# A change to a kernel

A Trainium2 kernel in raw Bass. Each change is traced through the code before it is run; then its result is given, and at the end why.

## The inputs

From the reference program:

~~~python
kernel_name = 'mk_hybrid_d1_jaxref_r8_d1f7bb'
~~~

The reference program's inputs, by name, type and shape:

~~~text
L0_attn_a_x: float32 [32, 256, 128]
L0_attn_a_Wq: float32 [128, 128]
L0_attn_a_bq: float32 [128]
L0_attn_a_Wk: float32 [128, 128]
L0_attn_a_bk: float32 [128]
L0_attn_a_Wv: float32 [64, 128]
L0_attn_a_bv: float32 [64]
L0_attn_a_Wqv: float32 [512, 128]
L0_attn_a_bqv: float32 [512]
L0_attn_a_Ws: float32 [1, 40]
L0_attn_a_bs: float32 [1]
L0_attn_a_Wf: float32 [128, 128]
L0_attn_a_bf: float32 [128]
L0_attn_a_Wr1: float32 [256, 128]
L0_attn_a_br1: float32 [256]
L0_attn_a_Wr2: float32 [128, 256]
L0_attn_a_br2: float32 [128]
L0_attn_a_g1: float32 [128]
L0_attn_a_b1: float32 [128]
L0_attn_a_g2: float32 [128]
L0_attn_a_b2: float32 [128]
L0_attn_b_W_q: float32 [128, 128]
L0_attn_b_W_k: float32 [128, 128]
L0_attn_b_W_v: float32 [128, 128]
L0_attn_b_W_o: float32 [128, 128]
L0_attn_b_beta_param: float32 [16]
L0_ffn_W1: float32 [8, 512, 128]
L0_ffn_b1: float32 [8, 512]
L0_ffn_W2: float32 [8, 128, 512]
L0_ffn_b2: float32 [8, 128]
~~~

## The kernel

This version passes the check below. Parts that the changes do not touch are left out, as marked.

~~~python
import concourse.bass as bass
import concourse.mybir as mybir
from contextlib import ExitStack
F32 = mybir.dt.float32
BF16 = mybir.dt.bfloat16
ALU = mybir.AluOpType
ACT = mybir.ActivationFunctionType
AX = mybir.AxisListType
P = 128
NB, T = 32, 256
NT = T // P
H, HD, R, QK = 16, 8, 8, 32
# ... lines 13 to 24 left out
def active(j, u, lag, total=NB):
    return not isinstance(j, int) or 0 <= 2 * j + u - lag < total
# ... lines 27 to 45 left out
    def sb(name, shape, dt=F32):
        return ctx.enter_context(nc.sbuf_tensor(f"{prefix}_{name}", shape, dt))
# ... lines 48 to 50 left out
def attention_a(nc, d):
    ctx = ExitStack()
    with ctx:
        def sb(name, shape, dt=F32):
            return ctx.enter_context(nc.sbuf_tensor(name, shape, dt))
# ... lines 56 to 72 left out
        half = sb("a_half", [P, NT])
# ... lines 74 to 83 left out
        mv = sb("a_mv", [P, NT, 2])
# ... lines 85 to 113 left out
        bank = [ctx.enter_context(nc.psum_tensor(f"a_bank{i}", [P, 512], F32)) for i in range(8)]
# ... lines 115 to 134 left out
        norm_d = sem("a_norm_d")
        y_d = sem("a_y_d")
        z_d = sem("a_z_d")
# ... lines 138 to 165 left out
        SPLIT, NORM, MP, POST = 4, 6, 8, 9
        OFF, PVLAG = 13, 2
        S_AT = (0, 0, 1, 2, 2, 3, 4, 5, 6, 7, 8, 9, 10, 11, 12, 13)
        MT_AT = (10, 2)
        PIECES, STAGES, FOLDED = 4, 5, 8
        N_LOAD, N_LOAD_V = 4, 8
# ... lines 172 to 174 left out
        def _(sp):
            def load_weights():
                for dst, src in ((ident[:, :], d["ident"]), (cols[:, :], d["a_cols"]),
                                 (w_q[:, :], d["a_Wq"]), (w_k[:, :], d["a_Wk"])):
                    sp.dma_start(dst, src).then_inc(loaded, 16)
                for dst, src in ((vb_raw[:, 0, :], d["a_Wv_t"]), (vb_raw[:, 1, :], d["a_bv_b"]),
# ... lines 181 to 186 left out
                    sp.dma_start(dst, src).then_inc(loaded_v, 16)
# ... lines 188 to 203 left out
            def body(j, u):
# ... lines 205 to 226 left out
                if active(j, u, 0):
                    sp.wait_ge(split_d, (n + 1) * SPLIT)
# ... lines 229 to 261 left out
        def _(pool):
            pool.memset(half[:, :], -0.5).then_inc(half_d, 1)
            pool.wait_ge(half_d, 1)
            pool.wait_ge(loaded, N_LOAD * 16)
            eight = pick8[MROW:AROWS, :]
            one = lambda a: ident[MROW:AROWS, MROW + a * H // 2:MROW + (a + 1) * H // 2]
            pool.tensor_tensor(eight, one(0), one(1), ALU.add).then_inc(pick_d, 1)
            pool.wait_ge(pick_d, 1)
            pool.tensor_tensor(eight, eight, one(2), ALU.add).then_inc(pick_d, 1)
            pool.wait_ge(pick_d, 2)
            def spread(half_, b, o):
# ... lines 273 to 277 left out
                pool.tensor_scalar(q_st[o][MROW:AROWS, hs, :],
                                   mt[half_][MROW:AROWS, :].unsqueeze(1).broadcast_to([AROWS - MROW, H // 2, T]),
                                   1.0, 0.0, ALU.mult, ALU.add).then_inc(m_in[half_], 1)
                pool.wait_ge(m_in[half_], b + 1)
            def body(j, u):
# ... lines 283 to 286 left out
                if active(j, u, 0):
# ... lines 288 to 290 left out
                    def split(k, ins):
                        ins.then_inc(split_d, 1)
                        pool.wait_ge(split_d, n * SPLIT + k)
# ... lines 294 to 300 left out
                if active(j, u, -1):
                    pool.wait_ge(mv_d, (n + 2) * NT)
                    if not isinstance(j, int) or n >= 0:
                        pool.wait_ge(y_d, (n + 1) * NT)
                        pool.wait_ge(z_d, (n + 1) * NT)
                    def norm(k, ins):
                        ins.then_inc(norm_d, 1)
                        pool.wait_ge(norm_d, (n + 1) * NORM + k)
# ... lines 309 to 333 left out
                if isinstance(j, int) and 0 <= n < 2:
                    for half_ in range(2):
                        pool.tensor_scalar(k_st[i][MROW:AROWS, half_ * H // 2:(half_ + 1) * H // 2, :],
                                           eight.unsqueeze(2).broadcast_to([AROWS - MROW, H // 2, T]),
                                           1.0, 0.0, ALU.mult, ALU.add).then_inc(ones_d, 1)
# ... lines 339 to 341 left out
        def _(act):
            act.wait_ge(loaded, N_LOAD * 16)
            act.mul(b_qs[:, :], cols[:, 0:1], HD ** -0.5).then_inc(folded, 1)
            act.copy(ident16[:, :], ident[:, :]).then_inc(folded, 1)
            def values_weights():
# ... lines 347 to 351 left out
                act.mul(w_v[:, CQ:CQ + H], bank[0][:, 16:16 + H], QK ** -0.5).then_inc(folded, 1)
                act.copy(b_v[:, CC:CS], bank[0][:, 32:32 + R]).then_inc(folded, 1)
                act.activation(b_v[:, CQ:CQ + H], bank[0][:, 48:48 + H], ACT.Identity, scale=QK ** -0.5,
                               bias=cols[:, 4:5]).then_inc(folded, 1)
                act.copy(by_e(w_v[:, 0:RD]), by_r(vb_raw[:, 0, :])).then_inc(folded, 1)
                act.copy(by_e(b_v[:, 0:RD]), by_r(vb_raw[:, 1, :])).then_inc(folded, 1)
            def body(j, u):
                n = 2 * j + u
                i = u
                for s in range(H):
# ... lines 362 to 373 left out
                    if s == 2 and active(j, u, 0):
                        act.wait_ge(z_t, n + 1)
                        act.activation(xn[i][:, :], zv_ps[:, 0:T], ACT.Identity, scale=cols[:, 2:3],
                                       bias=cols[:, 3:4]).then_inc(xn_d, 1)
                    if s == 4 and active(j, u, 0):
                        act.wait_ge(qk_p, n + 1)
                        act.activation(qk[i][:, 0, :], qk_ps[:, 0:T], ACT.Identity, scale=HD ** -0.5,
                                       bias=b_qs[:, 0:1]).then_inc(qk_d, 1)
                        act.activation(qk[i][:, 1, :], qk_ps[:, T:2 * T], ACT.Identity,
                                       bias=cols[:, 1:2]).then_inc(qk_d, 1)
# ... lines 384 to 412 left out
                    if s >= H - NT and active(j, u, -1):
# ... lines 414 to 417 left out
                        act.activation(z[1 - i][:, t, :], y[1 - i][:, t, :], ACT.Copy, scale=r2[:, t:t + 1]
                                       ).then_inc(z_d, 1)
            pipeline(act, body, stages=STAGES, ahead=1)
        @block.tensor
        def _(pe):
            pe.wait_ge(loaded, N_LOAD * 16)
# ... lines 424 to 451 left out
            def body(j, u):
# ... lines 453 to 466 left out
                def shift(b, h, o, c):
# ... lines 468 to 492 left out
                for s in range(H):
# ... lines 494 to 499 left out
                    if s == 1 and active(j, u, 0):
                        if isinstance(j, int) and n in FOLD_AT:
                            pe.wait_ge(ffn_d, n)
                        pe.wait_ge(z_d, (n + 1) * NT)
# ... lines 504 to 508 left out
                    for half_ in range(2):
                        if s == MT_AT[half_] and active(j, u, half_ + 1):
                            b = n - half_ - 1
                            pe.wait_ge(mp_d, b * MP + 4 * (half_ + 1))
# ... lines 513 to 547 left out
        def _(dve):
# ... lines 549 to 557 left out
            def body(j, u):
# ... lines 559 to 561 left out
                def reduce_unit(w):
                    b = n - 1
                    dve.wait_ge(score, b * H + w + 1)
                    g, t = w // 2, w % 2
                    if w == 0 and later(2):
                        dve.wait_ge(mp_d, b * MP)
                    dve.tensor_reduce(nmax[:, t, 2 * g:2 * g + 2],
                                      s_ps[t][:, :].rearrange("p (h k) -> p h k", h=2), AX.X, ALU.max,
                                      negate=True).then_inc(maxed, 1)
                def split_max(half_, k):
# ... lines 572 to 574 left out
                    if k:
                        dve.wait_ge(mp_d, b * MP + 4 * half_ + k)
# ... lines 577 to 585 left out
                def moments(k):
                    t = k % NT
                    if k == 0:
                        dve.wait_ge(x_in, (n + 2) * 16)
                        if later(0):
                            dve.wait_ge(y_d, (n + 1) * NT)
                            dve.wait_ge(norm_d, (n + 1) * NORM)
                    if k < NT:
                        dve.bn_stats(stats[:, t, :], x[1 - i][:, t, :]).then_inc(stats_d, 1)
                    else:
                        dve.wait_ge(stats_d, (n + 1) * NT + t + 1)
                        apart(dve, spare)
                        dve.bn_aggr(mv[:, t, :], stats[:, t, :]).then_inc(mv_d, 1)
                def normed(t):
                    if t == 0:
                        dve.wait_ge(norm_d, (n + 2) * NORM)
                        if later(1):
                            dve.wait_ge(y_out, n * 16)
                            dve.wait_ge(z_d, n * NT)
                    dve.tensor_scalar(y[1 - i][:, t, :], x[1 - i][:, t, :], mv[:, t, 0:1], r1[:, t:t + 1],
                                      ALU.subtract, ALU.mult).then_inc(y_d, 1)
                def summed(t):
# ... lines 608 to 612 left out
                    dve.tensor_reduce(
                        ao[o][:, t, :].rearrange("p (h e) -> p h e", h=H),
                        prod[o][:, :, :].rearrange("p (h i) (e r) -> p i h e r", i=NT, r=R)[:, t],
                        AX.X, ALU.add).then_inc(ao_d, 1)
                def new_values():
# ... lines 618 to 624 left out
                    dve.tensor_tensor(vp[o][:, :, :], zv_ps[:, 0:NT * VC].rearrange("p (i c) -> p i c", i=NT),
                                      b_v[:, :].unsqueeze(1).broadcast_to([P, NT, VC]), ALU.add).then_inc(v_d, 1)
                def weigh(k, b, o):
# ... lines 628 to 637 left out
                    by_head = lambda a: a[:, :, :].rearrange("p (h i) r -> p h i r", i=NT)
# ... lines 639 to 695 left out
                if active(j, u, -1):
                    for t in range(NT):
                        normed(t)
# ... lines 699 to 703 left out
def dense(nc, d):
    ctx = ExitStack()
    with ctx:
        sb, sem = memory(nc, ctx, "b")
        NU, C = NB // 2, 2 * NT
# ... lines 709 to 715 left out
        half = sb("half", [P, C])
# ... lines 717 to 723 left out
        stats, mv = two("stats", [P, C, 6]), two("mv", [P, C, 2])
        var, rs = two("var", [P, C]), two("rs", [P, C])
        negm, shift = two("negm", [P, C]), two("shift", [P, C])
        bank = [ctx.enter_context(nc.psum_tensor(f"b_bank{i}", [P, 512], F32)) for i in range(8)]
# ... lines 728 to 741 left out
        norm_d = [sem(f"norm_d{i}") for i in range(2)]
        z_d = [sem(f"z_d{i}") for i in range(2)]
        zt_p, on_d = sem("zt_p"), sem("on_d")
# ... lines 745 to 748 left out
        N_LOAD, N_LATE, NORM = 4, 3, 4
# ... lines 750 to 753 left out
        later = lambda j, n, k: not isinstance(j, int) or n >= k
        flat = lambda a: a[:, :, :].rearrange("p c f -> p (c f)")
        block = ctx.enter_context(nc.Block())
        @block.sync
        def _(sp):
            def load_weights():
                for dst, src in ((ident[:, :], d["ident"]), (w_f[:, :], d["a_Wf_t"]), (b_f[:, :], d["a_bf_b"]),
                                 (cols[:, :], d["b_cols"])):
                    sp.dma_start(dst, src).then_inc(loaded, 16)
                for dst, src in ((w_r1[:, :, :].rearrange("p a f -> p (a f)"), d["a_Wr1_t"]),
                                 (w_r2[:, :, :], d["a_Wr2_t"].rearrange("(a p) f -> p a f", p=P)),
                                 (b_r2[:, :], d["a_br2_b"])):
                    sp.dma_start(dst, src).then_inc(loaded_late, 16)
# ... lines 767 to 808 left out
        def _(pool):
            pool.memset(half[:, :], -0.5).then_inc(half_d, 1)
            pool.wait_ge(half_d, 1)
            pool.wait_ge(loaded, N_LOAD * 16)
            def norm(k, n):
                pool.wait_ge(mv_d[k], (n + 1) * C)
                apart(pool, spare)
                pool.tensor_scalar(var[k][:, :], mv[k][:, :, 1], EPS, 1.0, ALU.add, ALU.mult).then_inc(norm_d[k], 1)
                pool.tensor_scalar(negm[k][:, :], mv[k][:, :, 0], -1.0, 1.0, ALU.mult, ALU.mult
                                   ).then_inc(norm_d[k], 1)
                pool.wait_ge(norm_d[k], NORM * n + 2)
                pool.tensor_tensor(rs[k][:, :], var[k][:, :], half[:, :], ALU.pow).then_inc(norm_d[k], 1)
                pool.wait_ge(norm_d[k], NORM * n + 3)
                pool.tensor_tensor(shift[k][:, :], negm[k][:, :], rs[k][:, :], ALU.mult).then_inc(norm_d[k], 1)
            rows = lambda a: a[:, :].unsqueeze(1).broadcast_to([P, C, P])
            def body(j, u):
                n, i = 2 * j + u, u
                if has(j, u, 0):
# ... lines 827 to 829 left out
                    pool.tensor_tensor(yb[i][:, :, :], y[i][:, :, :], rows(b_f), ALU.add).then_inc(yb_d, 1)
                if has(j, u, 2):
                    if later(j, n, 3):
                        pool.wait_ge(z_d[1], (n - 2) * C)
# ... lines 834 to 838 left out
                    pool.tensor_tensor(xb[i][:, :, :], x1[i][:, :, :],
                                       wc[i][:, 1, :].unsqueeze(1).broadcast_to([P, C, P]), ALU.add
                                       ).then_inc(xb_d, 1)
                if has(j, u, 0):
                    if isinstance(j, int) and n == 0:
                        pool.wait_ge(loaded_late, N_LATE * 16)
# ... lines 845 to 847 left out
                    pool.tensor_tensor(xr[i][:, :, :], x[i][:, :, :], rows(b_r2), ALU.add).then_inc(xr_d, 1)
                    if later(j, n, 1):
                        pool.wait_ge(z_d[0], n * C)
# ... lines 851 to 853 left out
                    pool.tensor_tensor(xr[i][:, :, :], xr[i][:, :, :], r[i][:, :, :], ALU.add).then_inc(xr_d, 1)
            pipeline(pool, body, NU, 4, ahead=1)
        @block.scalar
        def _(act):
            act.wait_ge(loaded, N_LOAD * 16)
            def normed(k, n, src, dst):
                act.wait_ge(norm_d[k], NORM * (n + 1))
                for c in range(C):
                    act.activation(dst[:, c, :], src[:, c, :], ACT.Identity, scale=rs[k][:, c:c + 1],
                                   bias=shift[k][:, c:c + 1]).then_inc(z_d[k], 1)
            def body(j, u):
# ... lines 865 to 870 left out
                if has(j, u, 1):
                    if later(j, n, 3):
                        act.wait_ge(zt_p, n - 2)
                    normed(0, n - 1, r[1 - i], z[1 - i])
                    act.wait_ge(zt_p, n)
                    if later(j, n, 3):
                        act.wait_ge(h_p, 2 * (n - 2))
                    act.activation(on[1 - i][:, :], zt_ps[:, :], ACT.Identity, scale=cols[:, 2:3], bias=cols[:, 3:4]
                                   ).then_inc(on_d, 1)
                if has(j, u, 2):
                    if later(j, n, 4):
                        act.wait_ge(z1t_p, n - 3)
                    normed(1, n - 2, x1[i], z1[i])
                if has(j, u, 1):
                    if later(j, n, 3):
                        act.wait_ge(f_p, n - 2)
                    for c in range(2):
                        act.wait_ge(h_p, 2 * (n - 1) + c + 1)
                        act.activation(hid[1 - i][:, c, :], h_ps[c][:, :], ACT.Relu, bias=cols[:, c:c + 1]
# ... lines 890 to 897 left out
        def _(pe):
            pe.wait_ge(loaded, N_LOAD * 16)
            def turn(dst, src):
                for c in range(C):
                    mm = pe.transpose(dst[:, c * P:(c + 1) * P], src[:, c, :], ident[:, :])
                return mm
            def body(j, u):
# ... lines 905 to 919 left out
                if has(j, u, 1):
                    pe.wait_ge(z_d[0], n * C)
                    if later(j, n, 2):
                        pe.wait_ge(on_d, n - 1)
                    turn(zt_ps, z[1 - i]).then_inc(zt_p, 1)
# ... lines 925 to 932 left out
                if has(j, u, 1):
                    pe.wait_ge(on_d, n)
                    if isinstance(j, int) and n == 1:
                        pe.wait_ge(loaded_late, N_LATE * 16)
# ... lines 937 to 941 left out
                if has(j, u, 2):
                    pe.wait_ge(z_d[1], (n - 1) * C)
# ... lines 944 to 957 left out
        def _(dve):
            def moments(k, n, src):
                for c in range(C):
                    dve.bn_stats(stats[k][:, c, :], src[:, c, :]).then_inc(stat_d[k], 1)
                for c in range(C):
                    dve.wait_ge(stat_d[k], n * C + c + 1)
                    apart(dve, spare)
                    dve.bn_aggr(mv[k][:, c, :], stats[k][:, c, :]).then_inc(mv_d[k], 1)
            def body(j, u):
                n, i = 2 * j + u, u
                if has(j, u, 2):
                    dve.wait_ge(f_p, n - 1)
                    dve.wait_ge(xr_d, 2 * (n - 1))
                    if later(j, n, 4):
                        dve.wait_ge(xb_d, n - 3)
                        dve.wait_ge(z_d[1], (n - 3) * C)
                    dve.tensor_tensor(flat(x1[i]), f_ps[:, :], flat(xr[i]), ALU.add).then_inc(x1_d, 1)
                    dve.wait_ge(x1_d, n - 1)
                    if later(j, n, 3):
                        dve.wait_ge(norm_d[1], NORM * (n - 2))
                    moments(1, n - 2, x1[i])
                if has(j, u, 3):
# ... lines 980 to 983 left out
                    dve.tensor_tensor(flat(x2[1 - i]), g_ps[:, :], flat(xb[1 - i]), ALU.add).then_inc(x2_d, 1)
                if has(j, u, 0):
                    dve.wait_ge(r_p, n + 1)
                    dve.wait_ge(yb_d, n + 1)
                    if later(j, n, 2):
                        dve.wait_ge(xr_d, 2 * (n - 1))
                        dve.wait_ge(z_d[0], (n - 1) * C)
                    dve.tensor_tensor(flat(r[i]), r_ps[:, :], flat(yb[i]), ALU.add).then_inc(r_d, 1)
                    dve.wait_ge(r_d, n + 1)
                    if later(j, n, 1):
                        dve.wait_ge(norm_d[0], NORM * n)
                    moments(0, n, r[i])
            pipeline(dve, body, NU, 4, ahead=1)
def attention_b(nc, d):
    ctx = ExitStack()
    with ctx:
        sb, sem = memory(nc, ctx, "c")
        SEG = 64
        NS = T // SEG
        HV = H * HD
        MW = HV + H
        VP = 2 * 2 * (HD + 1)
        WIN = 96
        VW = VP * (H // 2 - 1) + WIN
        BROWS = SEG + NPART * H // 2
        ST = 8
        S_AT = (1, 2, 4, 5)
# ... lines 1011 to 1017 left out
        pick, late = sb("pick", [BROWS, H // 4, 2, SEG], BF16), two("late", [BROWS, T], BF16)
        pick8 = sb("pick8", [P, H // 2])
        causal32 = sb("causal32", [P, P + SEG])
        diag = sb("diag", [P, MW])
        beta = sb("beta", [P, 4])
        bexp = sb("bexp", [P, 1])
        half = sb("half", [P, NT])
        wc = two("wc", [P, 2, P])
        x = two("x", [P, NT, P])
# ... lines 1027 to 1032 stand in the diff
        q_st, k_st = two("q_st", [P, H, T], BF16), two("k_st", [P, H, T], BF16)
        pos, neg, nexp = (sb(a, [P, 2, T]) for a in ("pos", "neg", "nexp"))
        sg = two("sg", [P, NS, 2, SEG])
        skn = sb("skn", [P, NS - 1, P])
        uv = two("uv", [P, NS - 1, MW])
        mz, mzt = sb("mz", [P, MW]), sb("mzt", [P, MW])
        dn, dr = sb("dn", [P, NS - 1, H]), sb("dr", [P, NS - 1, H])
        am = two("am", [P, NS - 1, P])
        vs = sb("vs", [P, NS, P])
# ... lines 1042 to 1049 left out
        bank = [ctx.enter_context(nc.psum_tensor(f"c_bank{i}", [P, 512], F32)) for i in range(6)]
        ps_a, ps_b, ps_c, s_ps = *bank[0:3], bank[3:5]
        t_ps = bank[5][:, 0:T]
        o_ps = ctx.enter_context(nc.psum_tensor("c_o_bank", [P, NT, 512], F32))
        mt_ps = ps_a[SEG:BROWS, 0:T // 2].bitcast(BF16)
# ... lines 1055 to 1061 left out
        norm_d = [sem(f"norm_d{i}") for i in range(2)]
        z_d, zt_p, zt_d = sem("z_d"), sem("zt_p"), sem("zt_d")
        kq_p, kq_d = sem("kq_p"), sem("kq_d")
        pn_d, nexp_d, sg_d = sem("pn_d"), sem("nexp_d"), sem("sg_d")
# ... lines 1066 to 1070 left out
        sk_p, sk_d = sem("sk_p"), sem("sk_d")
# ... lines 1072 to 1074 left out
        read_d = sem("read_d")
        u_d = sem("u_d")
# ... lines 1077 to 1084 left out
        USES_A = [(at_d, 2, 3), (kq_d, 2, 0), (mt_d, 2, 1)]
# ... lines 1086 to 1091 left out
                return
            for m, (s, per, lag) in enumerate(uses):
                done = min(n - lag - (m >= k) + 1, NB)
                if done > 0:
                    eng.wait_ge(s, done * per)
        later = lambda j, b, k: not isinstance(j, int) or b >= k
        pairs = lambda a: a.rearrange("(j u) (i p) f -> j u p i f", u=2, p=P)
# ... lines 1099 to 1105 stand in the diff
                                                                        e=HD + 1)[:, :, :, p]
        def turn(s):
            return (1, s - OFF) if s >= OFF else (2, s + ST - OFF)
        def before(lag, g):
            return (lag, g - 1) if g else (lag + 1, ST - 1)
        block = ctx.enter_context(nc.Block())
        @block.sync
        def _(sp):
            def load_weights():
                for dst, src in ((ident[:, :], d["ident"]),
                                 (w_kq[:, :, :].rearrange("p a f -> p (a f)"), d["b_Wkq_t"]),
                                 (w_v[:, :], d["b_Wv_t"])):
                    sp.dma_start(dst, src).then_inc(loaded, 16)
                for dst, src in ((causal32[:, :], d["causal"]), (diag[:, :], d["diag"]), (w_o[:, :], d["b_Wo_t"]),
                                 (beta[:, 0:1], d["b_beta"])):
                    sp.dma_start(dst, src).then_inc(loaded_late, 16)
            def body(j, u):
                n, i = 2 * j + u, u
                if active(j, u, -2):
# ... lines 1125 to 1128 left out
                    if later(j, n, 0):
                        sp.wait_ge(z_d, (n + 1) * NT)
# ... lines 1131 to 1149 left out
                def stack(h2):
# ... lines 1151 to 1156 left out
                    for a in range(NPART):
                        sp.dma_start(k_st[i][a * NPART * HD:(a + 1) * NPART * HD, hs, :],
                                     right(parts_dram[i, 0:NPART], hs)).then_inc(stack_in[i][h2], 16)
                if active(j, u, 0):
                    sp.wait_ge(split_d, (n + 1) * SPLIT)
# ... lines 1162 to 1180 left out
        def _(pool):
# ... lines 1182 to 1184 left out
            def value_consts(i):
                const(3 + 7 * i, pool.memset(uv[i][:, :, :], 0.0))
                const(4 + 7 * i, pool.memset(uv[i][0:SEG, :, HV:MW], 1.0))
                const(5 + 7 * i, pool.memset(vb[i][:, :, :], 0.0))
                for t in range(NT):
                    for h2 in range(2):
                        const(6 + 7 * i + 2 * t + h2, pool.memset(value_part(vb[i], t, h2)[:, :, :, HD:], 1.0))
            const(1, pool.memset(half[:, :], -0.5))
            const(2, pool.memset(skn[:, :, :], 0.0))
            def norm(k, b):
# ... lines 1195 to 1200 stand in the diff
                n, i = 2 * j + u, u
                if active(j, u, 1):
                    b, o = n - 1, 1 - i
                    pool.wait_ge(vs_d, 2 * (b + 1))
                    if later(j, b, 2):
                        pool.wait_ge(pv, (b - 1) * ST)
                    apart(pool, spare)
                    for k in range(VD):
                        t, h2 = k // 2, k % 2
                        pool.tensor_scalar(value_part(vb[o], t, h2)[:, :, :, 0:HD],
                                           vs[h2 * SEG:(h2 + 1) * SEG, 2 * t:2 * t + 2, :].rearrange(
                                               "k s (g a e) -> k s g a e", a=2, e=HD)[:, :, :, h2],
                                           1.0, 0.0, ALU.mult, ALU.add).then_inc(v_d, 1)
                        pool.wait_ge(v_d, VD * b + k + 1)
                        apart(pool, spare)
                if active(j, u, 0):
                    pool.wait_ge(kq_d, (n + 1) * 2)
                    if later(j, n, 2):
                        pool.wait_ge(parts_out, (n - 1) * 16)
                    def split(k, ins):
                        ins.then_inc(split_d, 1)
                        pool.wait_ge(split_d, n * SPLIT + k)
                        apart(pool, spare)
                    apart(pool, spare)
                    split(1, pool.tensor_scalar(parts[i][:, :, 0, :], kq[i][:, :, :], 1.0, 0.0, ALU.mult, ALU.add))
                    split(2, pool.tensor_tensor(rest[:, :, :], kq[i][:, :, :], parts[i][:, :, 0, :], ALU.subtract))
                    split(3, pool.tensor_scalar(parts[i][:, :, 1, :], rest[:, :, :], 1.0, 0.0, ALU.mult, ALU.add))
                    split(4, pool.tensor_tensor(parts[i][:, :, 2, :], rest[:, :, :], parts[i][:, :, 1, :],
                                                ALU.subtract))
# ... lines 1230 to 1234 left out
                if active(j, u, 0):
# ... lines 1236 to 1238 left out
                    pool.tensor_tensor(sg[i][:, :, :, :].rearrange("p s a t -> p a s t"),
                                       pos[:, :, :].rearrange("p a (s t) -> p a s t", s=NS),
                                       nexp[:, :, :].rearrange("p a (s t) -> p a s t", s=NS), ALU.add
                                       ).then_inc(sg_d, 1)
                if active(j, u, 3):
# ... lines 1244 to 1246 left out
                        pool.wait_ge(x4_d, b - 1)
                    pool.tensor_tensor(xb[1 - i][:, :, :], x3[1 - i][:, :, :],
                                       wc[1 - i][:, 1, :].unsqueeze(1).broadcast_to([P, NT, P]), ALU.add
                                       ).then_inc(xb_d, 1)
                if active(j, u, -1):
                    if later(j, n, 0):
# ... lines 1253 to 1259 stand in the diff
        def _(act):
            act.wait_ge(loaded, N_LOAD * 16)
            act.copy(ident16[:, :], ident[:, :]).then_inc(mask_d, 1)
            def masks():
                act.wait_ge(loaded_late, N_LATE * 16)
                act.copy(causal[:, :].rearrange("p (c f) -> p c f", c=4),
                         causal32[:, 0:P].unsqueeze(1).broadcast_to([P, 4, P])).then_inc(mask_d, 1)
                for k in range(2):
                    act.copy(late[k][0:SEG, :].rearrange("p (c f) -> p c f", c=NS),
                             causal32[0:SEG, P:].unsqueeze(1).broadcast_to([SEG, NS, SEG])).then_inc(mask_d, 1)
                act.copy(pick[0:SEG, :, :, :].rearrange("p g a k -> p (g a) k"),
                         ident[0:SEG, 0:SEG].unsqueeze(1).broadcast_to([SEG, H // 2, SEG])).then_inc(mask_d, 1)
                act.activation(bexp[:, :], beta[:, 0:1], ACT.Exp, scale=-1.0).then_inc(beta_d, 1)
            def body(j, u):
                n, i = 2 * j + u, u
                for s in range(ST):
# ... lines 1276 to 1279 left out
                        if g >= 4 or later(j, b, 1):
                            act.wait_ge(pv, b * ST + g - 3)
                        act.activation(prob[g % 4][:, :], t_ps, ACT.Exp).then_inc(exped, 1)
                    if s == 0 and active(j, u, 1):
                        b = n - 1
                        act.wait_ge(sk_p, b + 1)
                        if later(j, b, 1):
# ... lines 1287 to 1292 stand in the diff
                        if isinstance(b, int) and b == 0:
                            act.wait_ge(beta_d, 4)
                        if later(j, b, 1):
                            act.wait_ge(wo_p, b)
                        act.activation(at_b[:, :], ps_a[:, 0:T], ACT.Copy, scale=beta[:, 3:4]).then_inc(at_d, 1)
                    if s == 0 and active(j, u, 0):
                        act.wait_ge(zt_p, n + 1)
                        act.copy(zt[i][:, :, :, :], ps_b[:, 0:T].rearrange("p (s t) -> p s t", s=NS).unsqueeze(2)
                                 .broadcast_to([P, NS, 2, SEG])).then_inc(zt_d, 1)
                    if s == 1 and active(j, u, 0):
                        act.wait_ge(kq_p, n + 1)
                        act.copy(kq[i][:, 0, :], ps_a[:, 0:T]).then_inc(kq_d, 1)
                        act.mul(kq[i][:, 1, :], ps_a[:, T:2 * T], HD ** -0.5).then_inc(kq_d, 1)
                    if s == 3 and active(j, u, 0):
# ... lines 1307 to 1311 left out
                        act.copy(uv[i][0:SEG, :, 0:HV], ps_b[0:SEG, 0:(NS - 1) * P].rearrange("p (s f) -> p s f", f=P)
                                 ).then_inc(vs_d, 1)
                        if later(j, n, 1):
                            act.wait_ge(v_d, n * VD)
                        act.copy(vs[:, :, :].rearrange("p s f -> p (s f)"), ps_b[:, :]).then_inc(vs_d, 1)
                        act.wait_ge(pn_d, (n + 1) * 2)
                        if later(j, n, 1):
                            act.wait_ge(sg_d, n)
                        act.activation(nexp[:, :, :], neg[:, :, :], ACT.Exp).then_inc(nexp_d, 1)
                    for h2 in range(2):
                        if s == MT_AT[h2] and active(j, u, 1):
# ... lines 1323 to 1328 stand in the diff
                        act.copy(z4t[:, :], ps_b[:, 0:T]).then_inc(z4t_d, 1)
                if isinstance(j, int) and n == 0:
                    masks()
            pipeline(act, body, ahead=1)
        @block.tensor
        def _(pe):
            pe.wait_ge(loaded, N_LOAD * 16)
            def body(j, u):
                n, i = 2 * j + u, u
                o = 1 - i
                for s in range(ST):
                    lag, g = turn(s)
                    if active(j, u, lag):
# ... lines 1342 to 1350 left out
                        for c in range(NS):
                            cs = slice(c * SEG, (c + 1) * SEG)
                            for hh in range(2):
                                mm = pe.matmul(t_ps[hh * SEG:(hh + 1) * SEG, cs],
# ... lines 1355 to 1357 left out
                    if s in S_AT and active(j, u, 1):
                        b = n - 1
                        q = S_AT.index(s)
# ... lines 1361 to 1376 left out
                    if s == 0 and active(j, u, 1):
                        b = n - 1
                        pe.wait_ge(sg_d, b + 1)
                        if later(j, b, 1):
                            pe.wait_ge(read_d, b * 9)
                        apart(pe, spare)
                        for c in range(NS - 1):
                            mm = pe.transpose(ps_c[0:SEG, c * P:(c + 1) * P], sg[o][:, c, 0, :], ident[:, :])
                        mm.then_inc(sk_p, 1)
                    if s == 0 and active(j, u, 0):
                        pe.wait_ge(z_d, (n + 1) * NT)
# ... lines 1388 to 1390 left out
                        mm.then_inc(zt_p, 1)
                    lag, g = before(lag, g)
                    if active(j, u, lag):
                        b, st = n - lag, (i + lag) % 2
                        pe.wait_ge(exped, b * ST + g + 1)
                        if g == 0:
                            pe.wait_ge(v_d, (b + 1) * VD)
                            if later(j, b, 1):
                                pe.wait_ge(ad_d, b * AD)
# ... lines 1400 to 1404 left out
                    if s == 0 and active(j, u, 3):
                        b = n - 3
                        pe.wait_ge(ad_d, (b + 1) * AD)
                        pe.wait_ge(read_d, (b + 1) * 9)
                        free(pe, USES_A, 0, j, u)
                        for t in range(NT):
                            pe.transpose(ps_a[:, t * P:(t + 1) * P], ad[:, t, :], ident[:, :])
                        for c in range(NS - 1):
                            at = T + (c + 1) * SEG
                            mm = pe.transpose(ps_a[:, at:at + SEG], am[o][SEG:P, c, :], ident[SEG:P, SEG:P])
                        mm.then_inc(at_p, 1)
                    if s == 5 and active(j, u, 3):
                        b = n - 3
                        pe.wait_ge(z4_d, (b + 1) * NT)
                        free(pe, USES_B, 3, j, u)
                        for t in range(NT):
                            mm = pe.transpose(ps_b[:, t * P:(t + 1) * P], z4[:, t, :], ident[:, :])
                        mm.then_inc(z4_p, 1)
# ... lines 1423 to 1429 stand in the diff
                        pe.matmul(ps_c[:, 0:MW], skn[:, c, :], uv[o][:, c, :], start=True, stop=True
                                  ).then_inc(mem_p, 1)
# ... lines 1432 to 1438 stand in the diff
                        pe.wait_ge(at_d, 2 * (b + 1))
                        free(pe, USES_B, 1, j, u)
                        for t in range(NT):
                            mm = pe.matmul(ps_b[:, t * P:(t + 1) * P], at_b[:, t * P:(t + 1) * P], w_o[:, :],
                                           start=True, stop=True)
                        mm.then_inc(wo_p, 1)
                    if s == 1 and active(j, u, 0):
                        pe.wait_ge(zt_d, n + 1)
                        free(pe, USES_A, 1, j, u)
                        if later(j, n, 1):
                            pe.wait_ge(pn_d, n * 2)
                        pe.matmul(ps_a[:, 0:T], w_kq[:, 0, :], zt[i][:, :, 0, :], start=True, stop=True)
                        pe.matmul(ps_a[:, T:2 * T], w_kq[:, 1, :], zt[i][:, :, 0, :], start=True, stop=True
                                  ).then_inc(kq_p, 1)
                    if s == 3 and active(j, u, 0):
                        free(pe, USES_B, 2, j, u)
                        for c in range(NS):
# ... lines 1456 to 1459 left out
                    for h2 in range(2):
                        if s == MT_AT[h2] and active(j, u, 1):
                            b = n - 1
                            pe.wait_ge(mp_d, b * MP + 4 * (h2 + 1))
                            if h2:
                                pe.wait_ge(mt_d, 2 * b + 1)
                            else:
                                free(pe, USES_A, 2, j, u)
                                pe.wait_ge(pn_d, 2 * min(n + 1, NB) if isinstance(j, int) else 2 * (n + 1))
# ... lines 1469 to 1483 left out
        def _(dve):
            def stack_zeros(i):
                dve.memset(k_st[i][SEG:P, :, :].bitcast(F32), 0.0).then_inc(zeros_d[i], 1)
                dve.memset(q_st[i][SEG:P, :, :].bitcast(F32), 0.0).then_inc(zeros_d[i], 1)
            def picks():
                at = lambda a: ident[SEG:BROWS, SEG + a * H // 2:SEG + (a + 1) * H // 2]
                eight = pick8[SEG:BROWS, :]
                dve.tensor_tensor(eight, at(0), at(1), ALU.add).then_inc(pick_d, 1)
                dve.wait_ge(pick_d, 1)
                dve.tensor_tensor(eight, eight, at(2), ALU.add).then_inc(pick_d, 1)
                dve.wait_ge(pick_d, 2)
                dve.tensor_copy(pick[SEG:BROWS, :, :, :].rearrange("p g a k -> p (g a) k"),
                                eight.unsqueeze(2).broadcast_to([BROWS - SEG, H // 2, SEG])).then_inc(pick_d, 1)
            def mixing():
                dve.wait_ge(loaded_late, N_LATE * 16)
# ... lines 1499 to 1502 left out
                link0(2, dve.tensor_scalar(beta[:, 1:2], bexp[:, :], 1.0, None, ALU.add))
                link0(3, dve.reciprocal(beta[:, 2:3], beta[:, 1:2]))
                link0(4, dve.tensor_tensor(beta[:, 3:4], bexp[:, :], beta[:, 2:3], ALU.mult))
            def moments(k, b, src):
                for t in range(NT):
                    dve.bn_stats(stats[k][:, t, :], src[:, t, :]).then_inc(stat_d[k], 1)
                for t in range(NT):
                    dve.wait_ge(stat_d[k], b * NT + t + 1)
                    apart(dve, spare)
                    dve.bn_aggr(mv[k][:, t, :], stats[k][:, t, :]).then_inc(mv_d[k], 1)
            def normed(k, b, src, dst, done):
                dve.wait_ge(norm_d[k], 2 * (b + 1))
                for t in range(NT):
                    dve.tensor_scalar(dst[:, t, :], src[:, t, :], mv[k][:, t, 0:1], rs[k][:, t:t + 1],
                                      ALU.subtract, ALU.mult).then_inc(done, 1)
            def body(j, u):
                n, i = 2 * j + u, u
                o = 1 - i
                def split_max(h2, k):
# ... lines 1522 to 1524 left out
                    if k:
                        dve.wait_ge(mp_d, b * MP + 4 * h2 + k)
# ... lines 1527 to 1530 left out
                    step = (lambda: dve.tensor_copy(high, nmax[:, :, hs]),
                            lambda: dve.tensor_tensor(nrest[:, :, hs], nmax[:, :, hs], high, ALU.subtract),
                            lambda: dve.tensor_copy(mid, nrest[:, :, hs]),
                            lambda: dve.tensor_tensor(low, nrest[:, :, hs], mid, ALU.subtract))[k]
                    step().then_inc(mp_d, 1)
                def reduce_unit(q, t):
                    b = n - 1
                    w = 2 * q + t
                    dve.wait_ge(score, b * ST + w + 1)
                    if w == 0 and later(j, b, 1):
                        dve.wait_ge(mp_d, b * MP)
                    dve.tensor_reduce(nmax[:, t, 4 * q:4 * q + 4],
                                      s_ps[t][:, :].rearrange("p (h k) -> p h k", h=4), AX.X, ALU.max,
                                      negate=True).then_inc(maxed, 1)
                def remember(c, k):
                    b = n - 1
                    if k == 0:
# ... lines 1548 to 1550 left out
                        dve.tensor_tensor((mzt if c else mz)[:, :], ps_c[:, 0:MW], diag[:, :], ALU.mult
                                          ).then_inc(mz_d, 1)
                    elif c:
                        dve.wait_ge(mz_d, b * 5 + 2 * c)
                        dve.wait_ge(read_p, b * 3 + c)
                        dve.tensor_tensor(mz[:, :], mz[:, :], mzt[:, :], ALU.add).then_inc(mz_d, 1)
                def read(c, k):
                    b = n - 1
                    if k:
                        dve.wait_ge(read_d, b * 9 + 3 * c + k)
                    else:
                        dve.wait_ge(read_p, b * 3 + c + 1)
                        if c == 0 and later(j, b, 2):
# ... lines 1564 to 1579 stand in the diff
                    if s == 4 and active(j, u, 3):
                        b = n - 3
                        if later(j, b, 1):
                            dve.wait_ge(z4_p, b)
                        normed(1, b, x3[o], z4, z4_d)
                    if s == 3 and active(j, u, 1):
# ... lines 1586 to 1597 stand in the diff
                        dve.wait_ge(at_d, 2 * b + 1)
                        dve.scalar_tensor_tensor(at_b[:, SEG:T], ps_a[:, T + SEG:2 * T], beta[:, 2:3],
                                                 at_b[:, SEG:T], ALU.mult, ALU.add).then_inc(at_d, 1)
# ... lines 1601 to 1616 stand in the diff
                        dve.wait_ge(xt_in, (b + 1) * 16)
                        if later(j, b, 2):
                            dve.wait_ge(xb_d, b - 1)
                        dve.tensor_tensor(flat(x3[o]), ps_b[:, 0:T], flat(xt[o]), ALU.add).then_inc(x3_d, 1)
                        dve.wait_ge(x3_d, b + 1)
                        if later(j, b, 1):
# ... lines 1623 to 1629 stand in the diff
                        dve.tensor_scalar(flat(neg), ps_a[:, :], 0.0, None, ALU.min).then_inc(pn_d, 1)
                    if s == 6 and active(j, u, 3):
                        b = n - 3
                        dve.wait_ge(g_p, b + 1)
                        dve.wait_ge(xb_d, b + 1)
# ... lines 1635 to 1644 stand in the diff
                        if later(j, b, 1):
                            dve.wait_ge(at_p, b)
                        out = [o_ps[h2 * SEG:(h2 + 1) * SEG, :, 0:VP * H // 2].rearrange(
                            "q t (g s a e) -> q t g s a e", s=2, a=2, e=HD + 1)[:, :, :, h2] for h2 in range(2)]
                        by_pair = lambda a, h2: a[h2 * SEG:(h2 + 1) * SEG, :, :].rearrange(
                            "q t (g a) -> q t g a", a=2)
                        for h2 in range(2):
                            dve.reciprocal(by_pair(dinv, h2), out[h2][:, :, :, :, HD]).then_inc(ad_d, 1)
                        dve.wait_ge(ad_d, AD * b + 2)
                        for h2 in range(2):
                            for t in range(NT):
                                dve.tensor_tensor(
                                    ad[h2 * SEG:(h2 + 1) * SEG, t, :].rearrange("q (g a e) -> q g a e", a=2, e=HD),
                                    out[h2][:, t, :, :, 0:HD],
                                    by_pair(dinv, h2)[:, t].unsqueeze(3).broadcast_to([SEG, H // 2, 2, HD]),
                                    ALU.mult).then_inc(ad_d, 1)
# ... lines 1661 to 1669 left out
def laid_out(I):
# ... lines 1671 to 1674 left out
    on_rows = lambda v: np.broadcast_to(v, (P, v.shape[0]))
    dh = np.arange(P).reshape(H, HD).T.ravel()
    ws = a("Ws")[0]
    sel_qv = np.zeros((H, QK, H), np.float32)
    sel_v = np.zeros((R, HD, R), np.float32)
# ... lines 1680 to 1686 left out
    diag = np.concatenate([(t % H)[:, None] == (t // HD)[None], (t % H)[:, None] == np.arange(H)[None]], 1)
    out = {
        "x": a("x"),
        "a_Wq": a("Wq")[dh].T, "a_Wk": a("Wk")[dh].T, "a_Wv_t": a("Wv").T, "a_Wv": a("Wv"), "a_Wqv": a("Wqv"),
        "a_bv_b": on_rows(a("bv")), "a_bv_r": np.broadcast_to(a("bv")[:, None], (RD, P)),
        "a_bqv_b": np.broadcast_to(a("bqv")[:, None], (QK * H, P)),
        "a_sel_qv": sel_qv.reshape(QK * H, H), "a_sel_v": sel_v.reshape(RD, R),
        "a_cols": np.stack([a("bq")[dh], a("bk")[dh], a("g1"), a("b1"), np.broadcast_to(a("bs"), P)], 1),
# ... lines 1695 to 1700 left out
        "b_Wv_t": b("W_v").T, "b_Wo_t": b("W_o").T, "b_beta": np.repeat(b("beta_param"), HD)[:, None],
# ... lines 1702 to 1726 left out
~~~

## The check

Each version is built for the chip and then run in the instruction-level simulator with its race detector on. The run must end, and the outputs must be finite and agree with the reference within bounds. A version can fail by a data race, a semaphore race, a deadlock, NaN or inf, wrong values, a read of memory that it has not written, or a refusal by the build. The simulator fills memory that was never written with NaN and refuses most reads of bytes that still belong to an earlier tile. The race detector takes semaphore waits and drains, with what follows from them, as order. Queue order serves between TensorE's matmuls and transposes, except in the row-tile case below; on another engine it does not order a compute instruction's write after an earlier compute instruction's read, whatever the distance. It also counts as data races, when nothing orders them, two engines on one PSUM bank and 32-partition quadrant, reads included; two matmuls from different row tiles of one tiling mode into one bank and quadrant; and two Pool instructions in which different Q7 cores both read or both write the same 16 partitions, the cores being counted from each operand's start partition. A wait on an engine's compute instruction covers its earlier compute instructions. Most reads of SBUF or PSUM bytes last written under another tensor's name are refused, padding included.

## Change 1, to the kernel above

~~~diff
--- before.py
+++ after.py
@@ -1027,6 +1027,7 @@
         z, zt = two("z", [P, NT, P]), two("zt", [P, NS, 2, SEG])
         stats, mv = two("stats", [P, NT, 6]), two("mv", [P, NT, 2])
         var, rs = two("var", [P, NT]), two("rs", [P, NT])
+        negm, shift = sb("negm", [P, NT]), sb("shift", [P, NT])
         kq = two("kq", [P, 2, T])
         rest = sb("rest", [P, 2, T])
         parts = two("parts", [P, 2, NPART, T], BF16)
@@ -1099,7 +1100,8 @@
         x_dram, out_dram, wc_dram = pairs(d["x2"]), pairs(d["out"]), d["folded"]
         parts_dram = d["c_parts_dram"]
         flat = lambda a: a[:, :, :].rearrange("p c f -> p (c f)")
-        N_LOAD, N_LATE, SPLIT, MP, AD, VD = 3, 4, 4, 8, 6, 4
+        RD_AT = 2 * P
+        N_LOAD, N_LATE, SPLIT, MP, AD, VD, NORM = 3, 4, 4, 8, 6, 4, 4
         MT_AT = (3, 7)
         def value_part(a, t, p):
             return a[p * SEG:(p + 1) * SEG, t, 0:VP * H // 2].rearrange("k (g s a e) -> k s g a e", s=2, a=2,
@@ -1195,6 +1197,14 @@
                 pool.wait_ge(mv_d[k], (b + 1) * NT)
                 apart(pool, spare)
                 pool.tensor_scalar(var[k][:, :], mv[k][:, :, 1], EPS, 1.0, ALU.add, ALU.mult).then_inc(norm_d[k], 1)
+                if k == 0:
+                    pool.tensor_scalar(negm[:, :], mv[0][:, :, 0], -1.0, 1.0, ALU.mult, ALU.mult
+                                       ).then_inc(norm_d[0], 1)
+                    pool.wait_ge(norm_d[0], NORM * b + 2)
+                    pool.tensor_tensor(rs[0][:, :], var[0][:, :], half[:, :], ALU.pow).then_inc(norm_d[0], 1)
+                    pool.wait_ge(norm_d[0], NORM * b + 3)
+                    pool.tensor_tensor(shift[:, :], negm[:, :], rs[0][:, :], ALU.mult).then_inc(norm_d[0], 1)
+                    return
                 pool.wait_ge(norm_d[k], 2 * b + 1)
                 pool.tensor_tensor(rs[k][:, :], var[k][:, :], half[:, :], ALU.pow).then_inc(norm_d[k], 1)
             def body(j, u):
@@ -1253,7 +1263,7 @@
                         pool.wait_ge(z_d, (n + 1) * NT)
                     norm(0, n + 1)
                 if isinstance(j, int) and -1 <= n < 1:
-                    pool.wait_ge(norm_d[0], 2 * (n + 2))
+                    pool.wait_ge(norm_d[0], NORM * (n + 2))
                     value_consts(n + 1)
             pipeline(pool, body, ahead=1)
         @block.scalar
@@ -1287,6 +1297,8 @@
                             act.wait_ge(mem_p, b * 3)
                         act.copy(skn[0:SEG, :, :].rearrange("p s f -> p (s f)"),
                                  ps_c[0:SEG, 0:(NS - 1) * P]).then_inc(sk_d, 1)
+                        act.mul(skn[SEG:P, 1:NS - 1, :].rearrange("p s f -> p (s f)"),
+                                ps_c[0:SEG, P:(NS - 1) * P], -1.0).then_inc(sk_d, 1)
                     if s == 0 and active(j, u, 3):
                         b = n - 3
                         act.wait_ge(at_p, b + 1)
@@ -1323,6 +1335,13 @@
                             b = n - 1
                             act.wait_ge(mt_p, 2 * b + h2 + 1)
                             act.copy(late[h2][SEG:BROWS, :], mt_ps).then_inc(mt_d, 1)
+                    if s == 6 and active(j, u, -1):
+                        act.wait_ge(norm_d[0], NORM * (n + 2))
+                        if later(j, n, 1):
+                            act.wait_ge(zt_p, n)
+                        for t in range(NT):
+                            act.activation(z[1 - i][:, t, :], x[1 - i][:, t, :], ACT.Identity,
+                                           scale=rs[0][:, t:t + 1], bias=shift[:, t:t + 1]).then_inc(z_d, 1)
                     if s == 5 and active(j, u, 3):
                         b = n - 3
                         act.wait_ge(z4_p, b + 1)
@@ -1423,7 +1442,7 @@
                     if s in (1, 3, 5) and active(j, u, 1):
                         b, c = n - 1, s // 2
                         if c == 0:
-                            pe.wait_ge(sk_d, b + 1)
+                            pe.wait_ge(sk_d, 2 * (b + 1))
                             pe.wait_ge(vs_d, b + 1)
                         else:
                             pe.wait_ge(u_d, b * 2 + c)
@@ -1432,7 +1451,8 @@
                     if s in (2, 4, 6) and active(j, u, 1):
                         b, c = n - 1, s // 2 - 1
                         pe.wait_ge(mz_d, b * 5 + 2 * c + 1)
-                        pe.matmul(ps_c[:, 0:MW], sg[o][:, c + 1, :, :].rearrange("p a t -> p (a t)"), mz[:, :],
+                        pe.matmul(ps_c[:, RD_AT:RD_AT + MW], sg[o][:, c + 1, :, :].rearrange("p a t -> p (a t)"),
+                                  mz[:, :],
                                   start=True, stop=True).then_inc(read_p, 1)
                     if s == 2 and active(j, u, 3):
                         b = n - 3
@@ -1564,16 +1584,18 @@
                             dve.wait_ge(at_p, b - 1)
                     by_head = lambda a: a.rearrange("p (h e) -> p h e", h=H)
                     if k == 0:
-                        dve.tensor_scalar(dn[:, c, :], ps_c[:, HV:MW], 1e-6, None, ALU.add).then_inc(read_d, 1)
+                        dve.tensor_scalar(dn[:, c, :], ps_c[:, RD_AT + HV:RD_AT + MW], 1e-6, None, ALU.add).then_inc(read_d, 1)
                     elif k == 1:
                         dve.reciprocal(dr[:, c, :], dn[:, c, :]).then_inc(read_d, 1)
                     elif k == 2:
-                        dve.tensor_tensor(by_head(am[o][:, c, :]), by_head(ps_c[:, 0:HV]),
-                                          dr[:, c, :].unsqueeze(2).broadcast_to([P, H, HD]), ALU.mult
+                        if c < 2:
+                            dve.tensor_tensor(by_head(uv[o][SEG:P, c + 1, 0:HV]),
+                                              by_head(ps_c[0:SEG, RD_AT:RD_AT + HV]),
+                                              dr[0:SEG, c, :].unsqueeze(2).broadcast_to([SEG, H, HD]), ALU.mult
+                                              ).then_inc(u_d, 1)
+                        dve.tensor_tensor(by_head(am[o][SEG:P, c, :]), by_head(ps_c[SEG:P, RD_AT:RD_AT + HV]),
+                                          dr[SEG:P, c, :].unsqueeze(2).broadcast_to([SEG, H, HD]), ALU.mult
                                           ).then_inc(read_d, 1)
-                    elif c < 2:
-                        dve.tensor_tensor(uv[o][0:SEG, c + 1, 0:HV], uv[o][0:SEG, c + 1, 0:HV],
-                                          am[o][0:SEG, c, :], ALU.subtract).then_inc(u_d, 1)
                 if isinstance(j, int) and n == 0:
                     stack_zeros(0)
                 for s in range(ST):
@@ -1586,12 +1608,15 @@
                         for k in range(MP // 2):
                             split_max(0, k)
                     if s in S_AT and active(j, u, 1):
-                        for t in range(NT):
-                            reduce_unit(S_AT.index(s), t)
+                        reduce_unit(S_AT.index(s), 0)
+                        if s in (2, 4):
+                            for k in range(3):
+                                read(s // 2 - 1, k)
+                        reduce_unit(S_AT.index(s), 1)
                     if s == 0 and active(j, u, -1):
                         dve.wait_ge(x_in, (n + 2) * 16)
                         if later(j, n, 0):
-                            dve.wait_ge(norm_d[0], 2 * (n + 1))
+                            dve.wait_ge(norm_d[0], NORM * (n + 1))
                         moments(0, n + 1, x[o])
                     if s == 0 and active(j, u, 3):
                         b = n - 3
@@ -1601,16 +1626,11 @@
                     if s in (1, 3, 5) and active(j, u, 1):
                         for k in range(2):
                             remember(s // 2, k)
-                    if s == 4 and active(j, u, 1):
-                        for k in range(4):
-                            read(1, k)
                     if s == 6 and active(j, u, 1):
                         for k in range(4):
                             split_max(1, k)
-                            read(2, k)
-                    if s == 2 and active(j, u, 1):
-                        for k in range(4):
-                            read(0, k)
+                            if k < 3:
+                                read(2, k)
                     if s == 2 and active(j, u, 3):
                         b = n - 3
                         dve.wait_ge(wo_p, b + 1)
@@ -1623,7 +1643,7 @@
                             dve.wait_ge(norm_d[1], 2 * b)
                         moments(1, b, x3[o])
                     if s == 1 and active(j, u, 0):
-                        dve.wait_ge(kq_d, (n + 1) * 2)
+                        dve.wait_ge(kq_p, n + 1)
                         if later(j, n, 1):
                             dve.wait_ge(sg_d, n)
                         dve.tensor_scalar(flat(pos), ps_a[:, :], 0.0, None, ALU.max).then_inc(pn_d, 1)
@@ -1635,10 +1655,6 @@
                         if later(j, b, 2):
                             dve.wait_ge(x4_out, (b - 1) * 16)
                         dve.tensor_tensor(flat(x4[o]), ps_b[:, 0:T], flat(xb[o]), ALU.add).then_inc(x4_d, 1)
-                    if s == 7 and active(j, u, -1):
-                        if later(j, n, 1):
-                            dve.wait_ge(zt_p, n)
-                        normed(0, n + 1, x[o], z[o], z_d)
                     if s == 7 and active(j, u, 2):
                         b = n - 2
                         dve.wait_ge(pv, (b + 1) * ST)
~~~

### Trace

1. Hunks in order.
   - New `negm` and `shift`, single SBUF buffers [128, 2].
   - `RD_AT = 256`, `NORM = 4`.
   - Pool `norm(0, b)` makes four increments of `norm_d[0]`, not two.
   - The Pool `value_consts` wait is rescaled to `NORM`.
   - ACT also writes the negated transpose into `skn[SEG:P, 1:NS-1]`, a second `sk_d`.
   - ACT writes z at s == 6 with two `z_d` increments.
   - PE waits `sk_d` for 2(b+1).
   - The read matmul goes to `ps_c[:, 256:400]`.
   - DVE `read`: k 2 writes `uv[SEG:P, c+1]` with `u_d`, then `am[SEG:P]` with `read_d`; k 3 is gone.
   - DVE `reduce_unit` is interleaved with `read` at s 2 and 4; at s 6 `read(2, k)` runs for k < 3.
   - The `moments` wait is rescaled to `NORM`.
   - The pos/neg step waits `kq_p` instead of `kq_d`.
   - DVE `normed(0, ...)` is removed.

2. Are the `norm_d[0]` counts consistent? Block 0: var is 1, negm 2, then `wait_ge(norm_d[0], NORM * b + 2)` with 2, pow 3, wait 3, shift 4. Block 1 waits for 6 and 7 and ends at 8. ACT at n = -1 waits `NORM * (n + 2)` = 4, and at n = 0 waits 8. DVE `moments` for block 1 waits 4. `norm_d[1]` keeps two per block, and `normed(1, ...)` waits 2(b+1). These agree.

3. Can single-buffered `shift` be overwritten while ACT reads it? Before `norm(0, n + 1)`, Pool has `pool.wait_ge(z_d, (n + 1) * NT)`: with n = 0 that is 2, both of block 0's activations. The same wait covers `rs[0]`. For z, ACT waits `zt_p` ≥ n; at n = 1 it writes z[0] for block 2 after block 0's transposes. PE then waits `z_d` for (n+1)·NT. ACT's read of x follows the DMA through the statistics behind `norm_d[0]`. Pool's var and negm operands start at partition 0, so each core stays on its own 16 partitions. These close.

4. Widths in `ps_c`: MW = 128 + 16 = 144. The memory matmul takes columns 0:144, the read matmul 256:400, the sk transposes 0:384 on partitions 0:64. All are within 512 columns, but still one bank. The new ACT multiply reads columns 128:384, which those transposes wrote, and writes `skn` on partitions 64:128, already memset to zero. PE's first memory matmul waits 2(b+1), so both ACT reads are complete. No fault here.

5. Does the DVE interleave cycle? At s = 2, unit t = 0 waits for a score, then `read(0, 0)` waits `read_p` b·3 + 1. PE issues that matmul in its s = 2 after `mz_d` b·5 + 1, which DVE gave at s = 1. At s = 4 the read needs `mz_d` b·5 + 3, given by `remember(1, k)` at s = 3. At s = 6 the read needs b·5 + 5, given at s = 5. `read_d` is still three per c, nine per block, and `u_d` two per block. No cycle appears in the printed lines.

6. Is `ps_c` free when `u_d` is posted? In k == 2 with c = 0, DVE first writes `uv[o][SEG:P, 1, 0:HV]` and posts `.then_inc(u_d, 1)`, and only then reads `ps_c[SEG:P, RD_AT:RD_AT + HV]` for `am`. PE at s = 3 runs `pe.wait_ge(u_d, b * 2 + c)` with c = 1, so b·2 + 1, and directly issues `pe.matmul(ps_c[:, 0:MW], skn[:, c, :], ...)`, all 128 partitions of the same bank. The `am` read comes after that increment, so the wait does not cover it. PE's printed `mp_d` wait at s = 3 comes later in its body; some score waits before it are left out. On the printed lines TensorE's write meets DVE's read in quadrants 2 and 3. In the old code `u_d` came with the fourth step, on `am`, with `read_d` waited first, so the PSUM read was complete.

7. Are ACT and DVE ordered on `ps_a` at s == 1? ACT has `act.wait_ge(kq_p, n + 1)`, then reads `ps_a[:, 0:T]` and `ps_a[:, T:2 * T]`, posting `kq_d`. DVE now has `dve.wait_ge(kq_p, n + 1)`, an optional `sg_d` ≥ n, and reads `ps_a[:, :]` twice. For n = 0 both pass at `kq_p` = 1. For n = 1 both pass at 2, and `sg_d` ≥ 1 speaks only for block 0. A middle block and the last, n = 31, look the same: `kq_p` ≥ 32 and `sg_d` ≥ 31. ACT has no `pn_d` wait until s == 3. The removed `kq_d` ≥ 2(n+1) was the edge from ACT's reads to DVE's.

8. Could two reads be harmless? `ps_a` is `bank[0]`, one 2 KiB bank, and both operands span all four quadrants. The Trainium skill's PSUM page states that a ScalarE read with a VectorE read on one bank and quadrant raises `PSUM_COLLISION`, even at disjoint columns, and that the hardware does not arbitrate. The check counts reads too. DVE's earlier waits in that slot concern blocks before n, so none implies `kq_d` for block n.

9. Remaining places. `am[0:SEG]` is no longer written, and the transposes read only `am[o][SEG:P, c, :]`. `uv[SEG:P, 0]` and the columns HV:MW of the lower half keep the memset zeros. The product with negated `skn` rows gives the subtraction that k 3 used to make. Values look right if timing is ignored.

10. Ranking: step 7 is unordered from block 0 on every schedule, in printed lines without a gap. Step 6 is a second PSUM conflict, found from block 0's second segment. No deadlock or uninitialised read was found ahead of them. The forecast is a data race, through a PSUM bank conflict between ScalarE and VectorE on `ps_a`.

Verdict before the run: it fails with a data race (chance of passing: 3 in 100).

### Result

The version failed with a data race.

~~~text
PsumBankConflict: PSUM bank conflict (core 0): Activation READ(c_bank0) and the earlier DVE READ(c_bank0) both use PSUM bank 0, partitions 0-31, and nothing orders them: the earlier instruction is DVE instruction #1668 and engine Activation is only synchronized with DVE instructions through #1660.
Prior Instruction I-12270 : DVE TensorScalarPtr out=[dt.float32@c_neg_set:[[512, 128], [1, 512]]] in=[dt.float32@c_bank0_set:[[512, 128], [1, 512]], 0] op0=AluOpType.min reverse0=False op1=AluOpType.bypass reverse1=False apply_transpose=False is_tensor_scalar_addr=False is_scalar_tensor_tensor=False is_tensor_tensor_scan=False negate_second_output=False  update:S[c_pn_d]++1
Current Instruction I-9099 : ACT TensorCopy wait:S[c_kq_p]>=1 out=[dt.float32@c_kq0_set:[[512, 128], [1, 256]]] in=[dt.float32@c_bank0_set:[[512, 128], [1, 256]]]  update:S[c_kq_d]++1
~~~

## Trying a fix

Step 7 found it: `kq_p` ≥ 1 admits both DVE's #1668 `neg` read and ACT's copy into `c_kq0` on `c_bank0`; ACT is synchronized only through #1660. DVE needs `kq_d` back. Step 6's early `u_d` likewise leaves the `am` read unprotected, so `u_d` must follow it.

~~~diff
--- before.py
+++ after.py
@@ -1589,4 +1589,7 @@
                         dve.reciprocal(dr[:, c, :], dn[:, c, :]).then_inc(read_d, 1)
                     elif k == 2:
+                        dve.tensor_tensor(by_head(am[o][SEG:P, c, :]), by_head(ps_c[SEG:P, RD_AT:RD_AT + HV]),
+                                          dr[SEG:P, c, :].unsqueeze(2).broadcast_to([SEG, H, HD]), ALU.mult
+                                          ).then_inc(read_d, 1)
                         if c < 2:
                             dve.tensor_tensor(by_head(uv[o][SEG:P, c + 1, 0:HV]),
@@ -1594,7 +1597,4 @@
                                               dr[0:SEG, c, :].unsqueeze(2).broadcast_to([SEG, H, HD]), ALU.mult
                                               ).then_inc(u_d, 1)
-                        dve.tensor_tensor(by_head(am[o][SEG:P, c, :]), by_head(ps_c[SEG:P, RD_AT:RD_AT + HV]),
-                                          dr[SEG:P, c, :].unsqueeze(2).broadcast_to([SEG, H, HD]), ALU.mult
-                                          ).then_inc(read_d, 1)
                 if isinstance(j, int) and n == 0:
                     stack_zeros(0)
@@ -1644,5 +1644,5 @@
                         moments(1, b, x3[o])
                     if s == 1 and active(j, u, 0):
-                        dve.wait_ge(kq_p, n + 1)
+                        dve.wait_ge(kq_d, (n + 1) * 2)
                         if later(j, n, 1):
                             dve.wait_ge(sg_d, n)
~~~

`kq_d` at 2(n+1) puts both ACT reads of `ps_a` before DVE's. With `am` first, the wait on `u_d` covers both reads of `ps_c` before the next memory matmul. Counts stay nine `read_d` and two `u_d` per block, and the last segment posts only `read_d`, which the next transposes await. No new wait cycle appears. The remaining risk is a fault in left-out lines, chiefly around ACT's new `z` writes, that the first race hid. Chance of passing: 85 in 100.

The patched version passed the check.

The patched version passes, so both bank orders are sufficient in the simulator; it was not run on a chip. Restoring `kq_d` cures the reported race. The swap orders the `am` read before PE's next matmul, but no run tested it alone. Given up are `kq_p` as the start of DVE's `ps_a` reads and posting `u_d` ahead of `am`. The rest of the change stays, and the printed lines show no further place to mend.

## Why change 1 failed

Two engines may not use one PSUM bank and 32-partition quadrant together, reads included. The rule comes from the check and the Trainium skill's PSUM page. Before the change, the `kq_d` wait kept DVE's reads of `ps_a` behind ACT's.

On a chip. That page measured ScalarE read against VectorE read raising `PSUM_COLLISION`, with wrong data for colliding readers, so a chip is exposed whenever the reads overlap (not run).

The trace in hindsight. The forecast of a data race on `ps_a` was right; steps 7 and 8 decided it. Step 6, the `am` read after `u_d` is posted, was not reported: the run stopped at the `ps_a` race. It rested partly on left-out score waits. The patched version orders that read too, but no run shows whether the swap was needed. Its pass also bears out steps 5 and 9 for the lines it kept: it met no deadlock and no wrong values.

To carry over. When a wait on a reader's semaphore is moved to the producer's semaphore, check whether the old wait also kept two engines from using one PSUM bank and quadrant together, reads included.
